# A change to a kernel

A Trainium2 kernel in raw Bass. Each change is traced through the code before it is run; then its result is given, and at the end why.

## The inputs

From the reference program:

~~~python
kernel_name = 'mk_prb_d1_jaxref_r8_8176f8'
_drawn_inputs = setup_inputs
def setup_inputs(seed: int=0):
    np.random.seed(seed)
    _w = jnp.asarray
    def _L0_attn_setup():
        import jax, jax.numpy as jnp
        import numpy as np
        B, S, D, H, DH = (4, 256, 128, 16, 64)
        SCALE = 1.0 / DH ** 0.5
        LN_EPS = 1e-05
        def _layer_norm(x, gamma, beta):
            mu = jnp.mean(x, axis=-1, keepdims=True)
            var = jnp.mean(jnp.square(x - mu), axis=-1, keepdims=True)
            return gamma * (x - mu) * jax.lax.rsqrt(var + LN_EPS) + beta
        key = jax.random.key(seed)
        ks = jax.random.split(key, 5)
        h = jax.random.normal(ks[0], (B, S, D), dtype=jnp.float32)
        Wq = SCALE * jax.random.normal(ks[1], (D, H * DH), dtype=jnp.float32)
        Wk = SCALE * jax.random.normal(ks[2], (D, H * DH), dtype=jnp.float32)
        Wv = SCALE * jax.random.normal(ks[3], (D, H * DH), dtype=jnp.float32)
        Wo = SCALE * jax.random.normal(ks[4], (H * DH, D), dtype=jnp.float32)
        gamma = jnp.ones((D,), dtype=jnp.float32)
        beta = jnp.zeros((D,), dtype=jnp.float32)
        return {'h': h, 'Wq': Wq, 'Wk': Wk, 'Wv': Wv, 'Wo': Wo, 'gamma': gamma, 'beta': beta}
    _L0_attn_in = _L0_attn_setup()
    def _L0_ffn_setup():
        import jax, jax.numpy as jnp
        import numpy as np
        D_MODEL, D_FF, N_EXPERTS, TOP_K = (128, 256, 8, 2)
        B, S = (2, 256)
        key = jax.random.key(seed)
        ks = jax.random.split(key, 6)
        sd = 1.0 / np.sqrt(D_MODEL)
        sf = 1.0 / np.sqrt(D_FF)
        return {'x': jax.random.normal(ks[0], (B, S, D_MODEL), jnp.float32), 'router_w': jax.random.normal(ks[1], (N_EXPERTS, D_MODEL), jnp.float32) * sd, 'gate_w': jax.random.normal(ks[2], (N_EXPERTS, D_MODEL, D_FF), jnp.float32) * sd, 'gate_b': jnp.zeros((N_EXPERTS, D_FF), jnp.float32), 'up_w': jax.random.normal(ks[3], (N_EXPERTS, D_MODEL, D_FF), jnp.float32) * sd, 'up_b': jnp.zeros((N_EXPERTS, D_FF), jnp.float32), 'down_w': jax.random.normal(ks[4], (N_EXPERTS, D_FF, D_MODEL), jnp.float32) * sf, 'down_b': jnp.zeros((N_EXPERTS, D_MODEL), jnp.float32)}
    _L0_ffn_in = _L0_ffn_setup()
    _d = {'L0_attn_h': _L0_attn_in['h'], 'L0_attn_Wq': _L0_attn_in['Wq'], 'L0_attn_Wk': _L0_attn_in['Wk'], 'L0_attn_Wv': _L0_attn_in['Wv'], 'L0_attn_Wo': _L0_attn_in['Wo'], 'L0_attn_gamma': _L0_attn_in['gamma'], 'L0_attn_beta': _L0_attn_in['beta'], 'L0_ffn_router_w': _L0_ffn_in['router_w'], 'L0_ffn_gate_w': _L0_ffn_in['gate_w'], 'L0_ffn_gate_b': _L0_ffn_in['gate_b'], 'L0_ffn_up_w': _L0_ffn_in['up_w'], 'L0_ffn_up_b': _L0_ffn_in['up_b'], 'L0_ffn_down_w': _L0_ffn_in['down_w'], 'L0_ffn_down_b': _L0_ffn_in['down_b']}
    _x0 = _d['L0_attn_h']
    _d['L0_attn_h'] = jax.random.normal(jax.random.fold_in(jax.random.key(seed), 1), (4, 512, 128), dtype=_x0.dtype)
    del _x0
    return _d
def setup_inputs(seed=0):
    import zlib
    import numpy as np
    out = dict(_drawn_inputs(seed))
    spreads = {'L0_attn_gamma': (1.0, 0.2),
     'L0_attn_beta': (0.0, 0.1),
     'L0_ffn_gate_b': (0.0, 0.339),
     'L0_ffn_up_b': (0.0, 0.336),
     'L0_ffn_down_b': (0.0, 0.1)}
    factors = {}
    for name, (base, spread) in spreads.items():
        noise = np.random.default_rng([zlib.crc32(name.encode()), seed]).standard_normal(out[name].shape)
        drawn = base * np.exp(spread * noise) if base else spread * noise
        out[name] = jnp.asarray(drawn.astype(out[name].dtype))
    for name, factor in factors.items():
        out[name] = (out[name] * factor).astype(out[name].dtype)
    return out
~~~

## The kernel

This version passes the check below.

~~~python
from contextlib import ExitStack
import concourse.bass as bass
from concourse import mybir
ALU = mybir.AluOpType
ACT = mybir.ActivationFunctionType
AX = mybir.AxisListType
F32 = mybir.dt.float32
F32R = mybir.dt.float32r
P = 128
B, S, D = 4, 512, 128
T = B * S
NT = T // P
TB = S // P
DH = 64
NP = 8
E = 8
F = 256
NF = F // P
EPS = 1e-5
SCALE = DH ** -0.5
def layer_kernel(nc: bass.Bass, x, wq, wk, wv, wo, gamma, beta, router_w,
                 gate_w, gate_b, up_w, up_b, down_w, down_b, out):
    xr = x.rearrange("b (t p) d -> p (b t) d", p=P)
    outr = out.rearrange("b (t p) d -> p (b t) d", p=P)
    with ExitStack() as ctx:
        def sb(stack, name, shape, dt=F32):
            return stack.enter_context(nc.sbuf_tensor(name, shape, dt))
        def sem(name):
            return ctx.enter_context(nc.semaphore(name))
        ident = sb(ctx, "ident", [P, P])
        ones = sb(ctx, "ones", [P, P])
        x_in = sb(ctx, "x_in", [P, NT, D])
        xn = sb(ctx, "xn", [P, NT, D])
        xt_hi = sb(ctx, "xt_hi", [P, T], F32R)
        xt_lo = sb(ctx, "xt_lo", [P, T], F32R)
        gb = sb(ctx, "gb", [P, 2, D])
        logit = sb(ctx, "logit", [P, NT, E])
        biast = sb(ctx, "biast", [P, 2, E * NF])
        down_bias = sb(ctx, "down_bias", [E, D])
        small = sb(ctx, "small", [P, 8, NT])
        psum = ctx.enter_context(nc.psum_tensor("psum", [P, 8, 512], F32))
        prepare_phase(nc, ctx, sb, sem, psum, ident, ones, x_in, xn, xt_hi, xt_lo, gb, logit, biast,
                      down_bias, small, xr, wq, wk, wv, wo, gamma, beta, router_w, gate_b, up_b, down_b)
        experts_phase(nc, sb, sem, psum, ident, ones, x_in, xn, xt_hi, xt_lo, gb, logit, biast, down_bias,
                      small, gate_w, up_w, down_w, outr)
def prepare_phase(nc, ctx, sb, sem, psum, ident, ones, x_in, xn, xt_hi, xt_lo, gb, logit, biast,
                  down_bias, small, xr, wq, wk, wv, wo, gamma, beta, router_w, gate_b, up_b, down_b):
    with ExitStack() as att:
        wqk = sb(att, "wqk", [P, 2, NP * P])
        wo_sb = sb(att, "wo_sb", [P, NP, D])
        v_all = sb(att, "v_all", [P, NT, NP * P])
        wqk_hi = sb(att, "wqk_hi", [P, 2, P], F32R)
        wqk_lo = sb(att, "wqk_lo", [P, 2, P], F32R)
        x_loaded = [sem(f"x_loaded{b}") for b in range(B)]
        wv_loaded = sem("wv_loaded")
        rows_loaded = sem("rows_loaded")
        weights_loaded = sem("weights_loaded")
        const_made = sem("const_made")
        wv_split = sem("wv_split")
        stat_step = sem("stat_step")
        var_ready = sem("var_ready")
        root_ready = sem("root_ready")
        xn_ready = sem("xn_ready")
        xt_turned = sem("xt_turned")
        xt_copied = sem("xt_copied")
        xt_hi_ready = sem("xt_hi_ready")
        xt_lo_ready = sem("xt_lo_ready")
        rows_turned = sem("rows_turned")
        rows_kept = sem("rows_kept")
        logits_ready = sem("logits_ready")
        logits_kept = sem("logits_kept")
        v_ready = sem("v_ready")
        v_kept_act = sem("v_kept_act")
        v_kept_dve = sem("v_kept_dve")
        w_split = sem("w_split")
        with ExitStack() as prep:
            xt = sb(prep, "xt", [P, T])
            rwt = sb(prep, "rwt", [P, E])
            wv_in = sb(prep, "wv_in", [P, NP * P])
            wv_hi = sb(prep, "wv_hi", [P, NP * P], F32R)
            wv_lo = sb(prep, "wv_lo", [P, NP * P], F32R)
            rows = sb(prep, "rows", [P, 3, D])
            grow = sb(prep, "grow", [1, 2, D])
            stats = sb(prep, "stats", [P, NT, 6])
            mv = sb(prep, "mv", [P, NT, 2])
            block = prep.enter_context(nc.Block())
            bank_x, bank_v = 0, 4
            bias_rows, router_rows = rows[0:2 * E * NF, 0, :], rows[0:E, 1, :]
            @block.sync
            def _(sp):
                for b in range(B):
                    sp.dma_start(x_in[:, TB * b:TB * b + TB, :], xr[:, TB * b:TB * b + TB, :])\
                      .then_inc(x_loaded[b], 16)
                sp.dma_start(wv_in[:, :], wv).then_inc(wv_loaded, 16)
                sp.dma_start(wqk[:, 0, :], wq).then_inc(weights_loaded, 16)
                sp.dma_start(wqk[:, 1, :], wk).then_inc(weights_loaded, 16)
                sp.dma_start(wo_sb[:, :, :], wo.rearrange("(n f) d -> f n d", f=P)).then_inc(weights_loaded, 16)
            @block.gpsimd
            def _(pool):
                pool.memset(ident[:, :], 0.0).then_inc(const_made, 1)
                pool.memset(ones[:, :], 1.0).then_inc(const_made, 1)
                pool.wait_ge(const_made, 2)
                pool.affine_select(out=ident[:, :], in_=ident[:, :], compare_op=ALU.not_equal, fill=1.0,
                                   base=0, pattern=[[-1, P]], channel_multiplier=1).then_inc(const_made, 1)
                pool.wait_ge(wv_loaded, 16)
                pool.tensor_copy(wv_hi[:, :], wv_in[:, :]).then_inc(wv_split, 1)
                pool.wait_ge(wv_split, 1)
                pool.tensor_tensor(wv_lo[:, :], wv_in[:, :], wv_hi[:, :].bitcast(F32), ALU.subtract)\
                    .then_inc(wv_split, 1)
            @block.scalar
            def _(act):
                act.dma_start(rows[0:E * NF, 0, :], gate_b.rearrange("e (c p) -> (e c) p", p=P))\
                   .then_inc(rows_loaded, 16)
                act.dma_start(rows[E * NF:2 * E * NF, 0, :], up_b.rearrange("e (c p) -> (e c) p", p=P))\
                   .then_inc(rows_loaded, 16)
                act.dma_start(router_rows, router_w).then_inc(rows_loaded, 16)
                act.dma_start(grow[:, 0, :], gamma.rearrange("(a n) -> a n", a=1)).then_inc(rows_loaded, 16)
                act.dma_start(grow[:, 1, :], beta.rearrange("(a n) -> a n", a=1)).then_inc(rows_loaded, 16)
                act.dma_start(down_bias[:, :], down_b).then_inc(rows_loaded, 16)
                for b in range(B):
                    act.wait_ge(var_ready, b + 1)
                    act.activation(small[:, 1, TB * b:TB * b + TB], small[:, 0, TB * b:TB * b + TB], ACT.Sqrt)\
                       .then_inc(root_ready, 1)
                for b in range(B):
                    act.wait_ge(xt_turned, b + 1)
                    act.activation(xt_hi[:, S * b:S * b + S], psum[:, bank_x + b, :], ACT.Copy)\
                       .then_inc(xt_hi_ready, 1)
                    act.activation(xt[:, S * b:S * b + S], psum[:, bank_x + b, :], ACT.Copy)\
                       .then_inc(xt_copied, 1)
                for t in range(NT):
                    act.wait_ge(v_ready, 2 * t + 1)
                    act.activation(v_all[:, t, 0:512], psum[:, bank_v + 2 * (t % 2), :], ACT.Copy)\
                       .then_inc(v_kept_act, 1)
            @block.vector
            def _(dve):
                step = 0
                for b in range(B):
                    g = slice(TB * b, TB * b + TB)
                    dve.wait_ge(x_loaded[b], 16)
                    for t in range(TB * b, TB * b + TB):
                        dve.bn_stats(stats[:, t, :], x_in[:, t, :]).then_inc(stat_step, 1)
                    step += TB
                    dve.wait_ge(stat_step, step)
                    for t in range(TB * b, TB * b + TB):
                        dve.bn_aggr(mv[:, t, :], stats[:, t, :]).then_inc(stat_step, 1)
                    step += TB
                    dve.wait_ge(stat_step, step)
                    dve.tensor_scalar(small[:, 0, g], mv[:, g, 1], EPS, None, ALU.add).then_inc(var_ready, 1)
                for b in range(B):
                    g = slice(TB * b, TB * b + TB)
                    dve.wait_ge(root_ready, b + 1)
                    step = reciprocal_root(dve, small, g, stat_step, step)
                    for t in range(TB * b, TB * b + TB):
                        dve.tensor_scalar(xn[:, t, :], x_in[:, t, :], mv[:, t, 0:1], small[:, 2, t:t + 1],
                                          ALU.subtract, ALU.mult).then_inc(xn_ready, 1)
                dve.wait_ge(weights_loaded, 48)
                dve.tensor_copy(wqk_hi[:, :, :], wqk[:, :, 0:P]).then_inc(w_split, 1)
                dve.wait_ge(w_split, 1)
                dve.tensor_tensor(wqk_lo[:, :, :], wqk[:, :, 0:P], wqk_hi[:, :, :].bitcast(F32), ALU.subtract)\
                   .then_inc(w_split, 1)
                for b in range(B):
                    dve.wait_ge(xt_hi_ready, b + 1)
                    dve.wait_ge(xt_copied, b + 1)
                    dve.tensor_tensor(xt_lo[:, S * b:S * b + S], psum[:, bank_x + b, :],
                                      xt_hi[:, S * b:S * b + S].bitcast(F32), ALU.subtract)\
                       .then_inc(xt_lo_ready, 1)
                dve.wait_ge(rows_turned, 1)
                dve.tensor_copy(biast[:, :, :].rearrange("p a n -> p (a n)"), psum[:, bank_x, 0:2 * E * NF])\
                   .then_inc(rows_kept, 1)
                dve.tensor_copy(rwt[:, :], psum[:, bank_x, 64:64 + E]).then_inc(rows_kept, 1)
                dve.tensor_copy(gb[:, :, :].rearrange("p a n -> p (a n)"), psum[:, bank_x, 128:128 + 2 * D])\
                   .then_inc(rows_kept, 1)
                for t in range(NT):
                    dve.wait_ge(v_ready, 2 * t + 2)
                    dve.tensor_copy(v_all[:, t, 512:1024], psum[:, bank_v + 1 + 2 * (t % 2), :])\
                       .then_inc(v_kept_dve, 1)
                dve.wait_ge(logits_ready, 1)
                dve.tensor_copy(logit[:, :, :].rearrange("p t e -> p (t e)"), psum[:, bank_x, 0:NT * E])\
                   .then_inc(logits_kept, 1)
            @block.tensor
            def _(pe):
                pe.wait_ge(const_made, 3)
                for b in range(B):
                    for k in range(TB):
                        pe.wait_ge(xn_ready, TB * b + k + 1)
                        mm = pe.transpose(psum[:, bank_x + b, P * k:P * k + P], xn[:, TB * b + k, :], ident[:, :])
                    mm.then_inc(xt_turned, 1)
                pe.wait_ge(rows_loaded, 96)
                pe.wait_ge(xt_lo_ready, 1)
                n = 2 * E * NF
                pe.transpose(psum[:, bank_x, 0:n], bias_rows, ident[0:n, 0:n])
                pe.transpose(psum[:, bank_x, 64:64 + E], router_rows, ident[0:E, 0:E])
                for a in range(2):
                    mm = pe.matmul(psum[:, bank_x, 128 + D * a:128 + D * a + D], ones[0:1, :], grow[:, a, :],
                                   start=True, stop=True)
                mm.then_inc(rows_turned, 1)
                pe.wait_ge(wv_split, 2)
                for t in range(NT):
                    pe.wait_ge(xt_lo_ready, t // TB + 1)
                    for half in range(2):
                        if t >= 2:
                            pe.wait_ge((v_kept_act, v_kept_dve)[half], t - 1)
                        bank = psum[:, bank_v + half + 2 * (t % 2), :]
                        cols, tok = slice(512 * half, 512 * half + 512), slice(P * t, P * t + P)
                        pe.matmul(bank, xt_hi[:, tok], wv_hi[:, cols], start=True, stop=False)
                        pe.matmul(bank, xt_hi[:, tok], wv_lo[:, cols], start=False, stop=False)
                        pe.matmul(bank, xt_lo[:, tok], wv_hi[:, cols], start=False, stop=True).then_inc(v_ready, 1)
                pe.wait_ge(rows_kept, 3)
                for t in range(NT):
                    mm = pe.matmul(psum[:, bank_x, E * t:E * t + E], xt[:, P * t:P * t + P], rwt[:, :],
                                   start=True, stop=True)
                mm.then_inc(logits_ready, 1)
        attention_phase(nc, att, sb, sem, psum, ident, ones, xn, xt_hi, xt_lo, wqk, wo_sb, v_all,
                        wqk_hi, wqk_lo, w_split)
def reciprocal_root(dve, small, g, stat_step, step):
    dve.reciprocal(small[:, 2, g], small[:, 1, g]).then_inc(stat_step, 1)
    dve.wait_ge(stat_step, step + 1)
    dve.tensor_tensor(small[:, 3, g], small[:, 2, g], small[:, 2, g], ALU.mult).then_inc(stat_step, 1)
    dve.wait_ge(stat_step, step + 2)
    dve.tensor_tensor(small[:, 3, g], small[:, 3, g], small[:, 0, g], ALU.mult).then_inc(stat_step, 1)
    dve.wait_ge(stat_step, step + 3)
    dve.tensor_scalar(small[:, 3, g], small[:, 3, g], -0.5, 1.5, ALU.mult, ALU.add).then_inc(stat_step, 1)
    dve.wait_ge(stat_step, step + 4)
    dve.tensor_tensor(small[:, 2, g], small[:, 2, g], small[:, 3, g], ALU.mult).then_inc(stat_step, 1)
    dve.wait_ge(stat_step, step + 5)
    return step + 5
def attention_phase(nc, att, sb, sem, psum, ident, ones, xn, xt_hi, xt_lo, wqk, wo_sb, v_all,
                    wqk_hi, wqk_lo, w_split):
    k_stack = sb(att, "k_stack", [P, 2, 2, S], F32R)
    q_stack = sb(att, "q_stack", [P, 2, 2, S], F32R)
    k_ones = sb(att, "k_ones", [DH + 2, 2, 2, S], F32R)
    q_max = sb(att, "q_max", [DH + 2, 2, 2, S], F32R)
    v_pair = sb(att, "v_pair", [P, 2, TB, P])
    probs = sb(att, "probs", [P, 2, TB, 2, S])
    psums = sb(att, "psums", [P, 3, 2, S])
    o_norm = sb(att, "o_norm", [P, S])
    inv_den = sb(att, "inv_den", [P, S])
    guess = sb(att, "guess", [P, S])
    o_raw = sb(att, "o_raw", [P, 2, S])
    share = sb(att, "share", [P, S])
    q_top = sb(att, "q_top", [P, 2, 2 * TB])
    neg = sb(att, "neg", [2 * TB, 2, 2, P], F32R)
    sc_bank, mx_bank = 0, 4
    q_bank, k_bank = mx_bank, mx_bank + 1
    o_psum = psum[:, 6, :]
    den_psum = psum[:, 7, :]
    turned = psum[0:2 * TB, q_bank, 0:P]
    ones_set = sem("ones_set")
    qk_ready = sem("qk_ready")
    hi_ready = sem("hi_ready")
    copied = [sem(f"copied{par}") for par in range(2)]
    o_copied = sem("o_copied")
    lo_ready = sem("lo_ready")
    top_scores = sem("top_scores")
    top_ready = sem("top_ready")
    top_turned = sem("top_turned")
    neg_ready = sem("neg_ready")
    max_rows = sem("max_rows")
    scores_ready = sem("scores_ready")
    probs_ready = sem("probs_ready")
    v_copied = [sem(f"v_copied{par}") for par in range(2)]
    part_sums = sem("part_sums")
    sums_ready = sem("sums_ready")
    pv_done = sem("pv_done")
    den_ready = sem("den_ready")
    log_ready = sem("log_ready")
    guess_ready = sem("guess_ready")
    inv_ready = sem("inv_ready")
    o_ready = sem("o_ready")
    wo_ready = sem("wo_ready")
    share_copied = sem("share_copied")
    added = sem("added")
    LAST = NP * B - 1
    def after(pair, b, n):
        return not isinstance(pair, int) or 4 * pair + b >= n
    def walk(eng, unit):
        for b in range(B):
            unit(0, b, 2)
        with eng.Fori(1, NP - 1) as pair:
            for b in range(B):
                unit(pair, b, 2)
        for b in range(B):
            unit(NP - 1, b, min(2, B - 1 - b))
    def following(pair, b, by=1):
        return (pair, b + by) if b + by < B else (pair + 1, b + by - B)
    def preceding(pair, b, by=1):
        return (pair, b - by) if b >= by else (pair - 1, b - by + B)
    with ExitStack() as run:
        block = run.enter_context(nc.Block())
        @block.tensor
        def _(pe):
            def project(pair, b):
                u, tok = 4 * pair + b, slice(S * b, S * b + S)
                pe.wait_ge(w_split, 2 * (pair + 1))
                for which, bank in ((1, k_bank), (0, q_bank)):
                    o = psum[:, bank, :]
                    if which == 0 and after(pair, b, 2):
                        pe.wait_ge(neg_ready, 2 * u)
                    elif which == 0 and after(pair, b, 1):
                        pe.wait_ge(neg_ready, 2)
                    pe.matmul(o, wqk_hi[:, which, :], xt_hi[:, tok], start=True, stop=False)
                    pe.matmul(o, wqk_lo[:, which, :], xt_hi[:, tok], start=False, stop=False)
                    pe.matmul(o, wqk_hi[:, which, :], xt_lo[:, tok], start=False, stop=True).then_inc(qk_ready, 1)
            def scores_for_max(pair, b, js):
                u, par = 4 * pair + b, b % 2
                for j in js:
                    h, qt = j // TB, j % TB
                    if j == 0:
                        pe.wait_ge(lo_ready, 4 * u + 4)
                    if j >= 2:
                        pe.wait_ge(top_ready, 8 * u + j - 1)
                    pe.matmul(psum[:, mx_bank + j % 2, :], q_stack[0:DH, par, h, P * qt:P * qt + P],
                              k_ones[0:DH, par, h, :], start=True, stop=True).then_inc(top_scores, 1)
            def turn_max(pair, b):
                u, par = 4 * pair + b, b % 2
                pe.wait_ge(top_ready, 8 * u + 8)
                pe.transpose(turned, q_top[:, par, :], ident[:, :]).then_inc(top_turned, 1)
            def scores_stacked(u, par, kt):
                for h in range(2):
                    pe.matmul(psum[:, sc_bank + 2 * (kt % 2) + h, :], k_stack[:, par, h, P * kt:P * kt + P],
                              q_stack[:, par, h, :], start=True, stop=False)
            def scores_rest(u, par, kt):
                for h in range(2):
                    mm = pe.matmul(psum[:, sc_bank + 2 * (kt % 2) + h, :], k_ones[:, par, h, P * kt:P * kt + P],
                                   q_max[:, par, h, :], start=False, stop=True)
                mm.then_inc(scores_ready, 1)
            def values(u, par, kt):
                for h in range(2):
                    mm = pe.matmul(o_psum[DH * h:DH * h + DH, :], v_pair[:, par, kt, DH * h:DH * h + DH],
                                   probs[:, par, kt, h, :], start=(kt == 0), stop=(kt == TB - 1))
                if kt == TB - 1:
                    mm.then_inc(pv_done, 1)
            def denominators(u, u_par):
                pe.wait_ge(sums_ready, u + 1)
                for h in range(2):
                    mm = pe.matmul(den_psum[DH * h:DH * h + DH, :], ones[:, 0:DH], psums[:, u_par, h, :],
                                   start=True, stop=True)
                mm.then_inc(den_ready, 1)
            def output_share(pair, b):
                u, par = 4 * pair + b, b % 2
                pe.wait_ge(o_ready, u + 1)
                for t in range(TB):
                    mm = pe.matmul(o_psum[:, P * t:P * t + P], o_norm[:, P * t:P * t + P],
                                   wo_sb[:, pair, :], start=True, stop=True)
                mm.then_inc(wo_ready, 1)
            def unit(pair, b, left):
                u, par = 4 * pair + b, b % 2
                pe.wait_ge(copied[par], 16 * (u - par) + 32)
                scores_stacked(u, par, 0)
                scores_stacked(u, par, 1)
                pe.wait_ge(max_rows, 32 * u + 32)
                scores_rest(u, par, 0)
                scores_rest(u, par, 1)
                if after(pair, b, 1):
                    pe.wait_ge(o_copied, u)
                if after(pair, b, 2):
                    output_share(*preceding(pair, b, 2))
                if left:
                    scores_for_max(*following(pair, b), range(0, 2))
                if after(pair, b, 1):
                    denominators(u - 1, 1 - par)
                if left:
                    scores_for_max(*following(pair, b), range(2, 3))
                pe.wait_ge(probs_ready, 4 * u + 1)
                scores_stacked(u, par, 2)
                scores_rest(u, par, 2)
                if left:
                    scores_for_max(*following(pair, b), range(3, 5))
                pe.wait_ge(probs_ready, 4 * u + 2)
                scores_stacked(u, par, 3)
                scores_rest(u, par, 3)
                if left:
                    scores_for_max(*following(pair, b), range(5, 6))
                pe.wait_ge(v_copied[par], 8 * (u - par) + 16)
                if after(pair, b, 2):
                    pe.wait_ge(share_copied, u - 1)
                values(u, par, 0)
                if left:
                    scores_for_max(*following(pair, b), range(6, 8))
                values(u, par, 1)
                pe.wait_ge(probs_ready, 4 * u + 3)
                values(u, par, 2)
                if left:
                    turn_max(*following(pair, b))
                pe.wait_ge(probs_ready, 4 * u + 4)
                values(u, par, 3)
                if left > 1:
                    project(*following(pair, b, 2))
            project(0, 0)
            scores_for_max(0, 0, range(8))
            turn_max(0, 0)
            project(0, 1)
            walk(pe, unit)
            pe.wait_ge(o_copied, LAST + 1)
            output_share(NP - 1, B - 2)
            denominators(LAST, 1)
            pe.wait_ge(share_copied, LAST)
            output_share(NP - 1, B - 1)
        @block.scalar
        def _(act):
            def upper(pair, b):
                u, par = 4 * pair + b, b % 2
                act.wait_ge(qk_ready, 2 * u + 1)
                for h in range(2):
                    act.activation(k_ones[0:DH, par, h, :], psum[DH * h:DH * h + DH, k_bank, :], ACT.Copy)\
                       .then_inc(hi_ready, 1)
                act.wait_ge(qk_ready, 2 * u + 2)
                for h in range(2):
                    act.activation(q_stack[0:DH, par, h, :], psum[DH * h:DH * h + DH, q_bank, :], ACT.Copy)\
                       .then_inc(hi_ready, 1)
            def copy_output(u, par):
                act.wait_ge(pv_done, u + 1)
                act.activation(o_raw[:, par, :], o_psum, ACT.Copy).then_inc(o_copied, 1)
            def guess_inverse(u):
                act.wait_ge(den_ready, u + 1)
                act.activation(guess[:, :], den_psum, ACT.Ln).then_inc(log_ready, 1)
                act.wait_ge(log_ready, u + 1)
                act.activation(guess[:, :], guess[:, :], ACT.Exp, scale=-1.0).then_inc(guess_ready, 1)
            def copy_share(u, first):
                act.wait_ge(wo_ready, u + 1)
                if not first:
                    act.wait_ge(added, u)
                act.activation(share[:, :], o_psum, ACT.Copy).then_inc(share_copied, 1)
            def exponent(u, par, kt):
                act.wait_ge(scores_ready, 4 * u + kt + 1)
                act.activation(probs[:, par, kt, :, :], psum[:, sc_bank + 2 * (kt % 2):sc_bank + 2 * (kt % 2) + 2, :],
                               ACT.Exp, scale=SCALE).then_inc(probs_ready, 1)
            def unit(pair, b, left):
                u, par = 4 * pair + b, b % 2
                if after(pair, b, 2):
                    act.wait_ge(sums_ready, u - 1)
                exponent(u, par, 0)
                exponent(u, par, 1)
                if after(pair, b, 2):
                    copy_share(u - 2, not after(pair, b, 3))
                if after(pair, b, 1):
                    guess_inverse(u - 1)
                exponent(u, par, 2)
                exponent(u, par, 3)
                copy_output(u, par)
                if left > 1:
                    upper(*following(pair, b, 2))
            act.preload_act_table_set("natural_log_exp_and_others")
            upper(0, 0)
            upper(0, 1)
            walk(act, unit)
            copy_share(LAST - 1, False)
            guess_inverse(LAST)
            copy_share(LAST, False)
        @block.vector
        def _(dve):
            def lower(pair, b):
                u, par = 4 * pair + b, b % 2
                for h in range(2):
                    dve.wait_ge(hi_ready, 4 * u + h + 1)
                    dve.tensor_tensor(k_stack[DH:P, par, h, :], psum[DH * h:DH * h + DH, k_bank, :],
                                      k_ones[0:DH, par, h, :].bitcast(F32), ALU.subtract).then_inc(lo_ready, 1)
                for h in range(2):
                    dve.wait_ge(hi_ready, 4 * u + h + 3)
                    dve.tensor_tensor(q_max[0:DH, par, h, :], psum[DH * h:DH * h + DH, q_bank, :],
                                      q_stack[0:DH, par, h, :].bitcast(F32), ALU.subtract).then_inc(lo_ready, 1)
            def maxima(pair, b, js):
                u, par = 4 * pair + b, b % 2
                for j in js:
                    dve.wait_ge(top_scores, 8 * u + j + 1)
                    dve.tensor_reduce(q_top[:, par, j:j + 1], psum[:, mx_bank + j % 2, :], AX.X, ALU.max)\
                       .then_inc(top_ready, 1)
            def negate(pair, b):
                u, par = 4 * pair + b, b % 2
                dve.wait_ge(top_turned, u + 1)
                dve.tensor_scalar(neg[:, par, 0, :], turned, -1.0, None, ALU.mult).then_inc(neg_ready, 1)
                dve.wait_ge(neg_ready, 2 * u + 1)
                dve.scalar_tensor_tensor(out=neg[:, par, 1, :], in0=turned, scalar=-1.0,
                                         in1=neg[:, par, 0, :].bitcast(F32), op0=ALU.mult, op1=ALU.subtract)\
                   .then_inc(neg_ready, 1)
            def invert(u):
                dve.wait_ge(guess_ready, u + 1)
                dve.tensor_tensor(inv_den[:, :], den_psum, guess[:, :], ALU.mult).then_inc(inv_ready, 1)
                dve.wait_ge(inv_ready, 2 * u + 1)
                dve.scalar_tensor_tensor(out=inv_den[:, :], in0=inv_den[:, :], scalar=2.0, in1=guess[:, :],
                                         op0=ALU.subtract, op1=ALU.mult).then_inc(inv_ready, 1)
            def split_weights(pair, u):
                dve.wait_ge(qk_ready, 2 * u + 2)
                src = wqk[:, :, bass.ds(pair * P, P)]
                dve.tensor_copy(wqk_hi[:, :, :], src).then_inc(w_split, 1)
                dve.wait_ge(w_split, 2 * pair + 1)
                dve.tensor_tensor(wqk_lo[:, :, :], src, wqk_hi[:, :, :].bitcast(F32), ALU.subtract)\
                   .then_inc(w_split, 1)
            def unit(pair, b, left):
                u = 4 * pair + b
                if left:
                    maxima(*following(pair, b), range(8))
                    negate(*following(pair, b))
                if after(pair, b, 1):
                    invert(u - 1)
                if left > 1:
                    lower(*following(pair, b, 2))
                if b == 1 and not (isinstance(pair, int) and pair == NP - 1):
                    split_weights(pair + 1, u + 2)
            dve.memset(k_ones[DH:DH + 2, :, :, :].rearrange("r a h s -> r (a h s)").bitcast(F32), 1.0)\
               .then_inc(ones_set, 1)
            lower(0, 0)
            maxima(0, 0, range(8))
            dve.wait_ge(ones_set, 1)
            negate(0, 0)
            lower(0, 1)
            walk(dve, unit)
            invert(LAST)
        @block.gpsimd
        def _(pool):
            def normalise(u, par):
                pool.wait_ge(o_copied, u + 1)
                pool.wait_ge(inv_ready, 2 * u + 2)
                pool.tensor_tensor(o_norm[:, :], o_raw[:, par, :], inv_den[:, :], ALU.mult).then_inc(o_ready, 1)
            def add_share(u, b, first):
                pool.wait_ge(share_copied, u + 1)
                if not first:
                    pool.wait_ge(added, u)
                total = xn[:, TB * b:TB * b + TB, :].rearrange("p t d -> p (t d)")
                pool.tensor_tensor(total, total, share[:, :], ALU.subtract).then_inc(added, 1)
            def unit(pair, b, left):
                u, par = 4 * pair + b, b % 2
                if after(pair, b, 2):
                    add_share(u - 2, (b + 2) % B, not after(pair, b, 3))
                pool.wait_ge(probs_ready, 4 * u + 2)
                if after(pair, b, 1):
                    pool.wait_ge(sums_ready, u)
                pool.tensor_tensor(psums[:, par, :, :], probs[:, par, 0, :, :], probs[:, par, 1, :, :], ALU.add)\
                    .then_inc(part_sums, 1)
                pool.wait_ge(probs_ready, 4 * u + 4)
                pool.tensor_tensor(psums[:, 2, :, :], probs[:, par, 2, :, :], probs[:, par, 3, :, :], ALU.add)\
                    .then_inc(part_sums, 1)
                pool.wait_ge(part_sums, 2 * u + 2)
                pool.tensor_tensor(psums[:, par, :, :], psums[:, par, :, :], psums[:, 2, :, :], ALU.add)\
                    .then_inc(sums_ready, 1)
                if after(pair, b, 1):
                    normalise(u - 1, 1 - par)
            walk(pool, unit)
            add_share(LAST - 1, B - 2, False)
            normalise(LAST, 1)
            add_share(LAST, B - 1, False)
        @block.sync
        def _(sp):
            def move_max(pair, b):
                u, par = 4 * pair + b, b % 2
                for part in range(2):
                    sp.wait_ge(neg_ready, 2 * u + part + 1)
                    row = q_max[DH + part:DH + part + 1, par, :, :].rearrange("r h (t q) -> r (h t) q", q=P)
                    sp.dma_start(row.bitcast(F32), neg[:, par, part, :].bitcast(F32)).then_inc(max_rows, 16)
            def copy_upper(pair, b):
                u, par = 4 * pair + b, b % 2
                sp.wait_ge(hi_ready, 4 * u + 2)
                sp.dma_start(k_stack[0:DH, par, :, :].bitcast(F32), k_ones[0:DH, par, :, :].bitcast(F32))\
                  .then_inc(copied[par], 16)
                sp.wait_ge(hi_ready, 4 * u + 4)
                sp.dma_start(q_stack[DH:P, par, :, :].bitcast(F32), q_stack[0:DH, par, :, :].bitcast(F32))\
                  .then_inc(copied[par], 16)
            def copy_v(pair, b):
                sp.dma_start(v_pair[:, b % 2, :, :], v_all[:, TB * b:TB * b + TB, bass.ds(pair * P, P)])\
                  .then_inc(v_copied[b % 2], 16)
            def unit(pair, b, left):
                if left and after(pair, b, 1):
                    sp.wait_ge(pv_done, 4 * pair + b)
                    copy_v(*following(pair, b))
                if left:
                    move_max(*following(pair, b))
                if left > 1:
                    copy_upper(*following(pair, b, 2))
            copy_upper(0, 0)
            copy_v(0, 0)
            copy_v(0, 1)
            move_max(0, 0)
            copy_upper(0, 1)
            walk(sp, unit)
def experts_phase(nc, sb, sem, psum, ident, ones, x_in, xn, xt_hi, xt_lo, gb, logit, biast, down_bias,
                  small, gate_w, up_w, down_w, outr):
    with ExitStack() as st:
        w_in = sb(st, "w_in", [P, 2, 2, F])
        w_hi = sb(st, "w_hi", [P, 2, 2, F], F32R)
        w_lo = sb(st, "w_lo", [P, 2, 2, F], F32R)
        wd = sb(st, "wd", [P, 2, NF, D])
        gated = sb(st, "gated", [P, 2, S])
        hid = sb(st, "hid", [P, 2, NF, S])
        bias_now = sb(st, "bias_now", [P, 2, 2, NF])
        y = sb(st, "y", [P, NT, D])
        prob = sb(st, "prob", [P, NT, E])
        rank = sb(st, "rank", [P, NT, E])
        above = sb(st, "above", [P, NT, E])
        probt = sb(st, "probt", [E, T])
        stats = sb(st, "stats2", [P, NT, 6])
        mv = sb(st, "mv2", [P, NT, 2])
        norm = sb(st, "norm", [P, NT, D])
        w_loaded = [sem(f"w_loaded{par}") for par in range(2)]
        w_parted = sem("w_parted")
        shifted = sem("shifted")
        exp_ready = sem("exp_ready")
        route_step = sem("route_step")
        prob_ready = sem("prob_ready")
        probt_turned = sem("probt_turned")
        probt_kept = sem("probt_kept")
        bias_set = sem("bias_set")
        bias_ready = sem("bias_ready")
        bias_kept = sem("bias_kept")
        gate_ready = sem("gate_ready")
        silu_ready = sem("silu_ready")
        hid_ready = sem("hid_ready")
        down_ready = sem("down_ready")
        y_added = sem("y_added")
        base_step = sem("base_step")
        base_var = sem("base_var")
        base_root = sem("base_root")
        out_ready = sem("out_ready")
        stored = sem("stored")
        gate_bank, down_bank = 0, 4
        block = st.enter_context(nc.Block())
        def experts(eng, expert):
            with eng.Fori(0, E // 2) as twice:
                for par in range(2):
                    expert(2 * twice + par, par)
        @block.sync
        def _(sp):
            def expert(e, par):
                sp.dma_start(w_in[:, par, 0, :], gate_w[bass.ds(e, 1), :, :].rearrange("e d f -> d (e f)"))\
                  .then_inc(w_loaded[par], 16)
                sp.dma_start(w_in[:, par, 1, :], up_w[bass.ds(e, 1), :, :].rearrange("e d f -> d (e f)"))\
                  .then_inc(w_loaded[par], 16)
                sp.dma_start(wd[:, par, :, :], down_w[bass.ds(e, 1), :, :].rearrange("e (c p) d -> p (e c) d", p=P))\
                  .then_inc(w_loaded[par], 16)
            expert(0, 0)
            expert(1, 1)
            with sp.Fori(1, E // 2) as twice:
                for par in range(2):
                    e = 2 * twice + par
                    sp.wait_ge(w_parted, 2 * e - 2)
                    sp.wait_ge(down_ready, 4 * e - 4)
                    expert(e, par)
            for b in range(B):
                sp.wait_ge(out_ready, b + 1)
                sp.dma_start(outr[:, TB * b:TB * b + TB, :], norm[:, TB * b:TB * b + TB, :]).then_inc(stored, 16)
            sp.wait_ge(stored, 16 * B)
        @block.gpsimd
        def _(pool):
            def split(twice, par, first):
                e = 2 * twice + par
                pool.wait_ge(w_loaded[par], 48 * twice + 48)
                if not first:
                    pool.wait_ge(gate_ready, 8 * e - 8)
                pool.tensor_tensor(w_hi[:, par, :, :], w_in[:, par, :, :],
                                   ones[:, 0:1].unsqueeze(2).to_broadcast([P, 2, F]), ALU.mult)\
                    .then_inc(w_parted, 1)
                pool.wait_ge(w_parted, 2 * e + 1)
                pool.tensor_tensor(w_lo[:, par, :, :], w_in[:, par, :, :], w_hi[:, par, :, :].bitcast(F32),
                                   ALU.subtract).then_inc(w_parted, 1)
            split(0, 0, True)
            split(0, 1, True)
            with pool.Fori(1, E // 2) as twice:
                for par in range(2):
                    split(twice, par, False)
        @block.tensor
        def _(pe):
            def gate_up(e, par, blk, c, first):
                step = 8 * e + 2 * blk + c
                if first and blk == 0:
                    pass
                else:
                    pe.wait_ge(hid_ready, step - 1)
                tok, f = slice(S * blk, S * blk + S), slice(P * c, P * c + P)
                for which in range(2):
                    o = psum[:, gate_bank + 2 * c + which, :]
                    pe.matmul(o, w_hi[:, par, which, f], xt_hi[:, tok], start=True, stop=False)
                    pe.matmul(o, w_lo[:, par, which, f], xt_hi[:, tok], start=False, stop=False)
                    mm = pe.matmul(o, w_hi[:, par, which, f], xt_lo[:, tok], start=False, stop=True)
                mm.then_inc(gate_ready, 1)
            def down(e, par, blk, first):
                n = 4 * e + blk
                pe.wait_ge(hid_ready, 2 * n + 2)
                if not (first and blk < 2):
                    pe.wait_ge(y_added, 4 * n - 4)
                for t in range(TB):
                    for c in range(NF):
                        mm = pe.matmul(psum[:, down_bank + blk % 2, P * t:P * t + P],
                                       hid[:, blk % 2, c, P * t:P * t + P], wd[:, par, c, :],
                                       start=(c == 0), stop=(c == NF - 1))
                mm.then_inc(down_ready, 1)
            def expert(e, par, first):
                pe.wait_ge(w_parted, 2 * e + 2)
                for blk in range(B):
                    for c in range(NF):
                        gate_up(e, par, blk, c, first)
                    if blk:
                        down(e, par, blk - 1, first)
                    elif not first:
                        down(e - 1, 1 - par, B - 1, False)
            expert(0, 0, True)
            pe.wait_ge(prob_ready, 1)
            for b in range(B):
                bank = 6 + b % 2
                if b >= 2:
                    pe.wait_ge(probt_kept, b - 1)
                for k in range(TB):
                    mm = pe.transpose(psum[0:E, bank, P * k:P * k + P], prob[:, TB * b + k, :], ident[:, :])
                mm.then_inc(probt_turned, 1)
            for b in range(B):
                bank = 6 + b % 2
                pe.wait_ge(probt_kept, B)
                if b >= 2:
                    pe.wait_ge(bias_kept, b - 1)
                for k in range(TB):
                    t = TB * b + k
                    mm = pe.matmul(psum[:, bank, P * k:P * k + P], probt[:, P * t:P * t + P], down_bias[:, :],
                                   start=True, stop=True)
                mm.then_inc(bias_ready, 1)
            expert(1, 1, False)
            with pe.Fori(1, E // 2) as twice:
                for par in range(2):
                    expert(2 * twice + par, par, False)
            down(E - 1, 1, B - 1, False)
        @block.scalar
        def _(act):
            act.wait_ge(base_var, 1)
            act.activation(small[:, 1, :], small[:, 0, :], ACT.Sqrt).then_inc(base_root, 1)
            act.wait_ge(shifted, 1)
            act.activation(prob[:, :, :], logit[:, :, :], ACT.Exp).then_inc(exp_ready, 1)
            def expert(e, par):
                act.wait_ge(bias_set, e + 1)
                for blk in range(B):
                    for c in range(NF):
                        step = 8 * e + 2 * blk + c
                        act.wait_ge(gate_ready, step + 1)
                        if not (isinstance(e, int) and e == 0 and blk == 0):
                            act.wait_ge(hid_ready, step - 1)
                        act.activation(gated[:, c, :], psum[:, gate_bank + 2 * c, :], ACT.Silu,
                                       bias=bias_now[:, par, 0, c:c + 1])\
                           .then_inc(silu_ready, 1)
            expert(0, 0)
            expert(1, 1)
            with act.Fori(1, E // 2) as twice:
                for par in range(2):
                    expert(2 * twice + par, par)
        @block.vector
        def _(dve):
            done = 0
            for t in range(NT):
                dve.bn_stats(stats[:, t, :], xn[:, t, :]).then_inc(base_step, 1)
            done += NT
            dve.wait_ge(base_step, done)
            for t in range(NT):
                dve.bn_aggr(mv[:, t, :], stats[:, t, :]).then_inc(base_step, 1)
            done += NT
            dve.wait_ge(base_step, done)
            dve.tensor_scalar(small[:, 0, :], mv[:, :, 1], EPS, None, ALU.add).then_inc(base_var, 1)
            n = 0
            dve.tensor_reduce(small[:, 4, :], logit[:, :, :], AX.X, ALU.max).then_inc(route_step, 1)
            n += 1
            dve.wait_ge(route_step, n)
            top = small[:, 4, :].unsqueeze(2).to_broadcast([P, NT, E])
            dve.tensor_tensor(logit[:, :, :], logit[:, :, :], top, ALU.subtract).then_inc(shifted, 1)
            dve.wait_ge(exp_ready, 1)
            dve.tensor_reduce(small[:, 5, :], prob[:, :, :], AX.X, ALU.add).then_inc(route_step, 1)
            n += 1
            dve.wait_ge(route_step, n)
            dve.reciprocal(small[:, 6, :], small[:, 5, :]).then_inc(route_step, 1)
            n += 1
            dve.wait_ge(route_step, n)
            inv = small[:, 6, :].unsqueeze(2).to_broadcast([P, NT, E])
            dve.tensor_tensor(prob[:, :, :], prob[:, :, :], inv, ALU.mult).then_inc(route_step, 1)
            dve.memset(rank[:, :, :], 0.0).then_inc(route_step, 1)
            n += 2
            dve.wait_ge(route_step, n)
            for k in range(E):
                for lo, hi, op in ((0, k + 1, ALU.is_gt), (k + 1, E, ALU.is_ge)):
                    if hi > lo:
                        other = prob[:, :, k:k + 1].to_broadcast([P, NT, hi - lo])
                        dve.tensor_tensor(above[:, :, lo:hi], other, prob[:, :, lo:hi], op).then_inc(route_step, 1)
                        n += 1
                dve.wait_ge(route_step, n)
                dve.tensor_tensor(rank[:, :, :], rank[:, :, :], above[:, :, :], ALU.add).then_inc(route_step, 1)
                n += 1
                dve.wait_ge(route_step, n)
            dve.scalar_tensor_tensor(out=prob[:, :, :], in0=rank[:, :, :], scalar=2.0, in1=prob[:, :, :],
                                     op0=ALU.is_lt, op1=ALU.mult).then_inc(route_step, 1)
            n += 1
            dve.wait_ge(route_step, n)
            dve.tensor_reduce(small[:, 5, :], prob[:, :, :], AX.X, ALU.add).then_inc(route_step, 1)
            n += 1
            dve.wait_ge(route_step, n)
            dve.tensor_scalar(small[:, 5, :], small[:, 5, :], 1e-9, None, ALU.add).then_inc(route_step, 1)
            n += 1
            dve.wait_ge(route_step, n)
            dve.reciprocal(small[:, 6, :], small[:, 5, :]).then_inc(route_step, 1)
            n += 1
            dve.wait_ge(route_step, n)
            dve.tensor_tensor(prob[:, :, :], prob[:, :, :], inv, ALU.mult).then_inc(prob_ready, 1)
            dve.wait_ge(base_root, 1)
            done = reciprocal_root(dve, small, slice(0, NT), base_step, done)
            flat = slice(0, NT)
            for t in range(NT):
                dve.tensor_scalar(norm[:, t, :], xn[:, t, :], mv[:, t, 0:1], small[:, 2, t:t + 1],
                                  ALU.subtract, ALU.mult).then_inc(base_step, 1)
            done += NT
            dve.wait_ge(base_step, done)
            gam = gb[:, 0:1, :].to_broadcast([P, NT, D])
            bet = gb[:, 1:2, :].to_broadcast([P, NT, D])
            for a, b2, op in ((norm[:, flat, :], gam, ALU.mult), (norm[:, flat, :], bet, ALU.add),
                              (norm[:, flat, :], x_in[:, flat, :], ALU.add)):
                dve.tensor_tensor(norm[:, :, :], a, b2, op).then_inc(base_step, 1)
                done += 1
                dve.wait_ge(base_step, done)
            def set_bias(e, par):
                if not isinstance(e, int) or e:
                    dve.wait_ge(silu_ready, 8 * e)
                dve.tensor_scalar(bias_now[:, par, :, :], biast[:, :, bass.ds(NF * e, NF)], 0.0, None, ALU.add)\
                   .then_inc(bias_set, 1)
                dve.wait_ge(bias_set, e + 1)
            def multiply(e, par, blk, c):
                step = 8 * e + 2 * blk + c
                dve.wait_ge(silu_ready, step + 1)
                if not (isinstance(e, int) and e == 0 and blk < 2):
                    dve.wait_ge(down_ready, 4 * e + blk - 1)
                dve.scalar_tensor_tensor(out=hid[:, blk % 2, c, :], in0=psum[:, gate_bank + 2 * c + 1, :],
                                         scalar=bias_now[:, par, 1, c:c + 1], in1=gated[:, c, :], op0=ALU.add, op1=ALU.mult)\
                   .then_inc(hid_ready, 1)
            def add_expert(e, blk, zero=False):
                n = 4 * e + blk
                dve.wait_ge(down_ready, n + 1)
                for k in range(TB):
                    t = TB * blk + k
                    if not zero:
                        dve.wait_ge(y_added, 4 * n + k - 15)
                    dve.scalar_tensor_tensor(out=y[:, t, :], in0=psum[:, down_bank + blk % 2, P * k:P * k + P],
                                             scalar=prob[:, t, bass.ds(e, 1)], in1=y[:, t, :],
                                             op0=ALU.mult, op1=ALU.add).then_inc(y_added, 1)
            def expert(e, par, first):
                set_bias(e, par)
                for blk in range(B):
                    for c in range(NF):
                        multiply(e, par, blk, c)
                    if blk:
                        add_expert(e, blk - 1, first)
                    elif not first:
                        add_expert(e - 1, B - 1, isinstance(e, int) and e == 1)
            set_bias(0, 0)
            for blk in range(2):
                for c in range(NF):
                    multiply(0, 0, blk, c)
            dve.memset(y[:, :, :], 0.0).then_inc(base_step, 1)
            done += 1
            dve.wait_ge(base_step, done)
            add_expert(0, 0, True)
            for blk in range(2, B):
                for c in range(NF):
                    multiply(0, 0, blk, c)
                add_expert(0, blk - 1, True)
            for b in range(B):
                dve.wait_ge(probt_turned, b + 1)
                dve.tensor_copy(probt[:, S * b:S * b + S], psum[0:E, 6 + b % 2, :]).then_inc(probt_kept, 1)
            for b in range(B):
                dve.wait_ge(bias_ready, b + 1)
                part = norm[:, TB * b:TB * b + TB, :].rearrange("p t d -> p (t d)")
                dve.tensor_tensor(part, psum[:, 6 + b % 2, :], part, ALU.add).then_inc(bias_kept, 1)
            expert(1, 1, False)
            with dve.Fori(1, E // 2) as twice:
                for par in range(2):
                    expert(2 * twice + par, par, False)
            add_expert(E - 1, B - 1)
            dve.wait_ge(bias_kept, B)
            for b in range(B):
                g = slice(TB * b, TB * b + TB)
                dve.wait_ge(y_added, 4 * (4 * (E - 1) + b) + TB)
                dve.tensor_tensor(norm[:, g, :], norm[:, g, :], y[:, g, :], ALU.add).then_inc(out_ready, 1)
_INS = ['L0_attn_h', 'L0_attn_Wq', 'L0_attn_Wk', 'L0_attn_Wv', 'L0_attn_Wo', 'L0_attn_gamma', 'L0_attn_beta',
        'L0_ffn_router_w', 'L0_ffn_gate_w', 'L0_ffn_gate_b', 'L0_ffn_up_w', 'L0_ffn_up_b', 'L0_ffn_down_w',
        'L0_ffn_down_b']
_OUTS = [((4, 512, 128), 'float32')]
def kernel(**inputs):
    import numpy as _np
    import concourse.bacc as _bacc
    from concourse import mybir as _mybir
    from concourse.bass_utils import run_bass_kernel_spmd as _run
    nc = _bacc.Bacc("TRN2", target_bir_lowering=False, num_devices=1)
    arrays, args = {}, []
    for name in _INS:
        a = _np.ascontiguousarray(inputs[name])
        arrays[f"in_{name}_dram"] = a
        args.append(nc.dram_tensor(f"in_{name}_dram", a.shape, _mybir.dt.from_np(a.dtype), kind="ExternalInput").ap())
    for i, (shape, dtype) in enumerate(_OUTS):
        dt = _mybir.dt.from_np(_np.dtype(dtype))
        args.append(nc.dram_tensor(f"out_{i}_dram", shape, dt, kind="ExternalOutput").ap())
    layer_kernel(nc, *args)
    r = _run(nc, [arrays], core_ids=[0])
    got = tuple(r.results[0][f"out_{i}_dram"] for i in range(len(_OUTS)))
    return got[0]
~~~

## The check

Each version is built for the chip and then run in the instruction-level simulator with its race detector on. The run must end, and the outputs must be finite and agree with the reference within bounds. A version can fail by a data race, a semaphore race, a deadlock, NaN or inf, wrong values, a read of memory that it has not written, or a refusal by the build. The simulator fills memory that was never written with NaN and refuses most reads of bytes that still belong to an earlier tile. The race detector takes semaphore waits and drains, with what follows from them, as order. Queue order serves between TensorE's matmuls and transposes, except in the row-tile case below; on another engine it does not order a compute instruction's write after an earlier compute instruction's read, whatever the distance. It also counts as data races, when nothing orders them, two engines on one PSUM bank and 32-partition quadrant, reads included; two matmuls from different row tiles of one tiling mode into one bank and quadrant; and two Pool instructions in which different Q7 cores both read or both write the same 16 partitions, the cores being counted from each operand's start partition. A wait on an engine's compute instruction covers its earlier compute instructions. Most reads of SBUF or PSUM bytes last written under another tensor's name are refused, padding included.

## Change 1, to the kernel above

~~~diff
--- before.py
+++ after.py
@@ -348,19 +348,21 @@
                 pe.wait_ge(copied[par], 16 * (u - par) + 32)
                 scores_stacked(u, par, 0)
                 scores_stacked(u, par, 1)
+                if after(pair, b, 2):
+                    pe.wait_ge(inv_ready, 2 * u - 3)
+                if after(pair, b, 1):
+                    denominators(u - 1, 1 - par)
                 pe.wait_ge(max_rows, 32 * u + 32)
                 scores_rest(u, par, 0)
                 scores_rest(u, par, 1)
+                if left:
+                    scores_for_max(*following(pair, b), range(0, 1))
                 if after(pair, b, 1):
                     pe.wait_ge(o_copied, u)
                 if after(pair, b, 2):
                     output_share(*preceding(pair, b, 2))
                 if left:
-                    scores_for_max(*following(pair, b), range(0, 2))
-                if after(pair, b, 1):
-                    denominators(u - 1, 1 - par)
-                if left:
-                    scores_for_max(*following(pair, b), range(2, 3))
+                    scores_for_max(*following(pair, b), range(1, 3))
                 pe.wait_ge(probs_ready, 4 * u + 1)
                 scores_stacked(u, par, 2)
                 scores_rest(u, par, 2)
~~~

### Trace

1. Hunk, all in PE `unit`. After the two `scores_stacked` calls (banks 0-3), an added `pe.wait_ge(inv_ready, 2 * u - 3)` for u>=2 and `denominators(u - 1, 1 - par)` (bank 7, `psums`, `sums_ready`, `den_ready`) for u>=1, now ahead of the `max_rows` wait. `scores_for_max` j=0 (bank 4) moves ahead of `o_copied` and `output_share`. j=1,2 follow `output_share`. The old `denominators` place is empty.

2. Does the new wait protect bank 7? `denominators(u-1)` overwrites the sums of u-2. Their readers are ACT `ACT.Ln` and DVE `inv_den = den_psum * guess`, the first op of `invert(u-2)`, whose increment makes `inv_ready` 2(u-2)+1 = 2u-3. For u=2 the wait is 1, for u=17 it is 31, for u=31 it is 59. The DVE op waited on `guess_ready`, so the Ln read is behind it too. At u=1 there is no earlier denominator, and the preparation block's use of bank 7 lies in an earlier Block. Only DVE increments `inv_ready`, in order, so no other increment can meet the wait.

3. The old place stood behind `output_share(u-2)`, whose `o_ready` wait of u-1 implied `inv_ready` 2u-2. The new wait is one lower, so what of `guess`? The second op of `invert(u-2)` still reads `guess` as `in1` when PE may already run `denominators(u-1)`. Would ACT then overwrite `guess` by Ln? ACT's unit u runs `copy_share(u - 2, ...)` before `guess_inverse(u - 1)`, and that waits `wo_ready` u-1. The increment comes from `output_share(u-2)` after `o_ready` u-1, from `normalise(u-2)` after `inv_ready` 2u-2. For u=2: wo_ready 1, o_ready 1, inv_ready 2. The second op has finished before Ln writes.

4. `inv_den` has the same exposure: `invert(u-1)` writes it, Pool `normalise(u-2)` reads it. DVE waits `guess_ready` u, produced by ACT after the `wo_ready` wait that implies `o_ready` u-1. The Pool read is therefore ordered first. In the tail, `copy_share(LAST - 1)` precedes `guess_inverse(LAST)`, and PE's tail still has `output_share` of unit 30 before `denominators(LAST, 1)`, implying inv_ready 62, above the needed 61.

5. `psums`: Pool unit u+1 writes the slot of u-1. It waits `probs_ready` 4(u+1)+2, which ACT gives after its unit u, which waited `den_ready` u. The PE read is complete. The producer side is `sums_ready` u, still inside `denominators`.

6. Is there a cycle? PE unit u first waits inv_ready 2u-3. DVE gets there in unit u-1 after `maxima(u)` and `negate(u)`, fed by PE unit u-1, then needs ACT `guess_inverse(u-2)`, fed by `denominators(u-2)` in PE unit u-1. Nothing in PE unit u is needed. `sums_ready` u needs exponents of u-1, scored in PE unit u-1, and `add_share(u-3)`, whose `share_copied` u-2 ACT gave in unit u-1. Pool's preceding `normalise(u-3)` needs inv_ready 2u-4 and o_copied u-2, both earlier. For u=1: sums_ready 1 needs only unit 0. The `max_rows` DMAs of u need `negate(u)`, already enabled by PE unit u-1. ACT's `copy_share(u-2)` waits for `output_share`, which now needs j=0 first: `lo_ready` 4(u+1)+4.

7. That `lo_ready` count comes from `lower(u+1)` in DVE unit u-1, after `invert(u-2)`, with `upper(u+1)` at the end of ACT unit u-1, after `copy_output(u-1)`, whose `pv_done` u is from PE unit u-1. No circular edge. For u=0, `lower(0, 1)` is in the prologue, giving lo_ready 8. For u=31 `left` is 0 and both calls are skipped.

8. Does j=0 or j=1 overwrite live data? Bank 4 holds the projected q, read by ACT and by `lower`; `lo_ready` covers both, including k in bank 5. The `turned` data of u was read before project(u+1), by `neg_ready` 2(u+1). j=2 still waits `top_ready`. The `q_top` slot written by the earlier maximum was last read by the transpose of u-1, which DVE awaited through `top_turned`.

9. Accumulation: banks 0-3 stay open between `scores_stacked` and `scores_rest`, while the new matmuls start only in bank 7. The Trainium skill's PSUM page says a first matmul clears flags in its own 2 KiB bank and quadrants only, so the open groups keep theirs. The two halves of bank 7 occupy disjoint quadrants, both with the full 128 rows, so no differing row tiles arise. Shapes and operands are unchanged.

10. The riskiest access is the earlier rewrite of `den_psum`, closed by `inv_ready` 2u-3; the subtler `guess` reuse is closed by ACT's `copy_share` before `guess_inverse`. No fault was found, so the forecast is a pass.

Verdict before the run: it passes the check (chance of passing: 93 in 100).

### Result

The version passed the check.

## Why change 1 passed

A near version failed with a data race:

~~~text
PsumBankConflict: PSUM bank conflict (core 0): PE WRITE(psum) and the earlier DVE READ(psum) both use PSUM bank 7, partitions 0-31, and nothing orders them: the earlier instruction is DVE instruction #142 and engine PE is only synchronized with DVE instructions through #141.
Prior Instruction I-1967 : DVE TensorTensor wait:S[guess_ready]>=1 out=[dt.float32@inv_den_set:[[512, 128], [1, 512]]] in=[dt.float32@psum_set+3584:[[4096, 128], [1, 512]], dt.float32@guess_set:[[512, 128], [1, 512]]] op=AluOpType.mult  update:S[inv_ready]++1
[cut]
~~~

From that version to this one:

~~~diff
--- before.py
+++ after.py
@@ -349,4 +349,6 @@
                 scores_stacked(u, par, 0)
                 scores_stacked(u, par, 1)
+                if after(pair, b, 2):
+                    pe.wait_ge(inv_ready, 2 * u - 3)
                 if after(pair, b, 1):
                     denominators(u - 1, 1 - par)
~~~

The move puts `denominators(u - 1, 1 - par)` ahead of `output_share(*preceding(pair, b, 2))`. Before the move, the `o_ready` wait there (value u-1) protected bank 7: `normalise(u-2)` had waited for `inv_ready` 2u-2, so both operations of `invert(u-2)` were complete.

In this version `pe.wait_ge(inv_ready, 2 * u - 3)` takes over. It is met by the first increment of `invert(u-2)`, on the operation that reads `den_psum`. At u=2 it waits for 1, and at u=31 for 59. The ACT `Ln` read is also ordered, because that DVE operation waited on `guess_ready`.

The near version lacks only this wait and its `if`. Its message names a PE write and the DVE read with `wait:S[guess_ready]>=1`, in bank 7. That is the first operation of `invert(0)`. PE is synchronized only through DVE instruction #141, and the reader is #142. The PE instruction is cut off; it is likely `denominators` of unit 1, issued in unit 2. The message states the decisive rule: two engines on one bank and the same partitions need an order.

The wait leaves the second operation of `invert(u-2)` possibly running, but that operation reads `guess` and `inv_den`, not PSUM. ACT rewrites `guess` only after `copy_share(u - 2, ...)`, whose `wo_ready` wait follows from `normalise(u-2)`.

On a chip. No chip run of this version is shown, and a pass in the simulator leaves that open.

The trace in hindsight. The forecast was right. Step 2 decided it: the count 2u-3 is the `den_psum` read of `invert(u-2)`, recounted as 1, 31 and 59 for u=2, 17 and 31. Steps 3 and 4 rightly close `guess` and `inv_den`, and the tail values 62 and 61 recount correctly.

Step 6 is false in "PE unit u first waits inv_ready 2u-3". The first wait is `pe.wait_ge(copied[par], 16 * (u - par) + 32)`, which stood there before the change, so the conclusion stands.

The result settles the cycle question of steps 6 and 7 for the simulator. No step rested on left-out lines.

To carry over. When a matmul that rewrites a PSUM bank moves ahead of work whose wait implied that the previous readers had finished, count which increment covers the last read of that bank, then check separately the SBUF buffers that the old wait also protected.
